# A change to a kernel

A Trainium2 kernel in Tile for eight cores. Each change is traced through the code before it is run; then its result is given, and at the end why.

## The inputs

From the reference program:

~~~python
kernel_name = 'mk_seq_preln_d1_jaxref_r8_4f601a'
_drawn_inputs = setup_float32
def setup_float32(seed: int=0):
    np.random.seed(seed)
    _w = jnp.asarray
    def _L0_attn_setup():
        import jax, jax.numpy as jnp
        import numpy as np
        DIM = 128
        B, T = (4, 512)
        CAP = 10.0
        EPS_N = 1e-06
        EPS_RMS = 1e-08
        def softcap(x, a=CAP):
            return a * jnp.tanh(x / a)
        key = jax.random.key(0)
        k1, k2 = jax.random.split(key)
        x = jax.random.normal(k1, (B, T, DIM), dtype=jnp.float32)
        W = jax.random.normal(k2, (DIM, 4 * DIM), dtype=jnp.float32) / np.sqrt(DIM)
        b = jnp.zeros((4 * DIM,), dtype=jnp.float32)
        input_bias = -jnp.ones((DIM,), dtype=jnp.float32)
        scale = jnp.ones((DIM,), dtype=jnp.float32)
        return {'x': x, 'W': W, 'b': b, 'input_bias': input_bias, 'scale': scale}
    _L0_attn_in = _L0_attn_setup()
    def _L0_ffn_setup():
        import jax, jax.numpy as jnp
        import numpy as np
        B, S, D, H, E, K, F = (1, 128, 128, 16, 8, 2, 512)
        def layernorm(x, g, b, eps=1e-05):
            m = x.mean(-1, keepdims=True)
            v = ((x - m) ** 2).mean(-1, keepdims=True)
            return (x - m) * jax.lax.rsqrt(v + eps) * g + b
        key = jax.random.key(0)
        ks = jax.random.split(key, 8)
        n = lambda k, shape, sc: jax.random.normal(k, shape, dtype=jnp.float32) * sc
        return {'x': n(ks[0], (B, S, D), 1.0), 'w_qkv': n(ks[1], (D, 3 * D), D ** (-0.5)), 'w_o': n(ks[2], (D, D), D ** (-0.5)), 'g1': jnp.ones((D,), jnp.float32), 'b1': jnp.zeros((D,), jnp.float32), 'wg': n(ks[3], (D, E), D ** (-0.5)), 'w1': n(ks[4], (E, D, F), D ** (-0.5)), 'bb1': jnp.zeros((E, F), jnp.float32), 'w2': n(ks[5], (E, F, D), F ** (-0.5)), 'bb2': jnp.zeros((E, D), jnp.float32), 'g2': jnp.ones((D,), jnp.float32), 'b2': jnp.zeros((D,), jnp.float32)}
    _L0_ffn_in = _L0_ffn_setup()
    _d = {'L0_attn_x': _L0_attn_in['x'], 'L0_attn_W': _L0_attn_in['W'], 'L0_attn_b': _L0_attn_in['b'], 'L0_attn_input_bias': _L0_attn_in['input_bias'], 'L0_attn_scale': _L0_attn_in['scale'], 'L0_ffn_w_qkv': _L0_ffn_in['w_qkv'], 'L0_ffn_w_o': _L0_ffn_in['w_o'], 'L0_ffn_g1': _L0_ffn_in['g1'], 'L0_ffn_b1': _L0_ffn_in['b1'], 'L0_ffn_wg': _L0_ffn_in['wg'], 'L0_ffn_w1': _L0_ffn_in['w1'], 'L0_ffn_bb1': _L0_ffn_in['bb1'], 'L0_ffn_w2': _L0_ffn_in['w2'], 'L0_ffn_bb2': _L0_ffn_in['bb2'], 'L0_ffn_g2': _L0_ffn_in['g2'], 'L0_ffn_b2': _L0_ffn_in['b2']}
    _x0 = _d['L0_attn_x']
    _d['L0_attn_x'] = jax.random.normal(jax.random.fold_in(jax.random.key(0), 1), (32, 256, 128), dtype=_x0.dtype)
    del _x0
    return _d
def setup_float32(seed=0):
    import zlib
    import numpy as np
    out = dict(_drawn_inputs(seed))
    spreads = {'L0_attn_b': (0.0, 0.1),
     'L0_attn_input_bias': (-1.0, 0.6),
     'L0_attn_scale': (1.0, 0.2),
     'L0_ffn_g1': (1.0, 0.2),
     'L0_ffn_b1': (0.0, 0.1),
     'L0_ffn_bb1': (0.0, 0.427),
     'L0_ffn_bb2': (0.0, 0.301),
     'L0_ffn_g2': (1.0, 0.2),
     'L0_ffn_b2': (0.0, 0.1)}
    factors = {}
    for name, (base, spread) in spreads.items():
        noise = np.random.default_rng([zlib.crc32(name.encode()), seed]).standard_normal(out[name].shape)
        drawn = base * np.exp(spread * noise) if base else spread * noise
        out[name] = jnp.asarray(drawn.astype(out[name].dtype))
    for name, factor in factors.items():
        out[name] = (out[name] * factor).astype(out[name].dtype)
    return out
def setup_inputs():
    return {k: jnp.asarray(v).astype(jnp.bfloat16) for k, v in setup_float32(0).items()}
~~~

## The kernel

This version passes the check below.

~~~python
import contextlib
from concourse import bass, mybir
from concourse.libnrt import PhysicalAddress, get_dma_mask_from_physical, logical_to_physical_core_id
from concourse.masks import make_identity
BF = mybir.dt.bfloat16
F32 = mybir.dt.float32
I32 = mybir.dt.int32
U32 = mybir.dt.uint32
ACT = mybir.ActivationFunctionType
OP = mybir.AluOpType
AX = mybir.AxisListType
LO, HI = 1e-30, 1e30
def input_shard_spec():
    return {"L0_attn_x": (("core_a", "core_b", "hbm"), None, None)}
def kernel(tc, ins, outs):
    nc = tc.nc
    x_d = ins["L0_attn_x"]
    out_d = outs[0]
    NB, S, D, E = 4, 256, 128, 8
    V, G, A, P, SY = nc.vector, nc.gpsimd, nc.scalar, nc.tensor, nc.sync
    def after(later, earlier):
        tc.add_manual_dep(later.ins, earlier.ins.name,
                          mybir.DependencyInfo(mybir.DependencyClass.NoSync, mybir.DependencyReason.DATA), reason="table order")
    es = contextlib.ExitStack()
    with es:
        cst = es.enter_context(tc.sbuf_pool(name="cst", bufs=1))
        wk = es.enter_context(tc.sbuf_pool(name="wk", bufs=2))
        per = es.enter_context(tc.sbuf_pool(name="per", bufs=1))
        front = es.enter_context(contextlib.ExitStack())
        front.enter_context(tc.block(name="front", schedule_with_timeline_sim=True))
        load_a = A.preload_act_table_set("natural_log_exp_and_others")
        x_n = per.tile([128, 8, D], BF, name="x_n")
        SY.dma_start(out=x_n[:, 0:2], in_=x_d[0].rearrange("(t p) d -> p t d", p=128))
        SY.dma_start(out=x_n[:, 2:4], in_=x_d[1].rearrange("(t p) d -> p t d", p=128))
        W = cst.tile([128, 512], BF, name="W")
        SY.dma_start(out=W[:], in_=ins["L0_attn_W"][:, :])
        SY.dma_start(out=x_n[:, 4:8], in_=x_d[2:4].rearrange("b (t p) d -> p (b t) d", p=128))
        rA = cst.tile([32, 128], BF, name="rA")
        G.memset(rA[:], 0.0)
        rB = cst.tile([64, 128], BF, name="rB")
        SY.dma_start(out=rA[1:5, :], in_=ins["L0_attn_b"][:].rearrange("(g d) -> g d", d=128))
        SY.dma_start(out=rA[0:1, :], in_=ins["L0_attn_input_bias"][:].unsqueeze(0))
        G.memset(rB[:], 0.0)
        SY.dma_start(out=rB[0:1, :], in_=ins["L0_attn_scale"][:].unsqueeze(0))
        SY.dma_start(out=rB[1:2, :], in_=ins["L0_ffn_g1"][:].unsqueeze(0))
        SY.dma_start(out=rB[2:3, :], in_=ins["L0_ffn_b1"][:].unsqueeze(0))
        SY.dma_start(out=rB[32:64, :], in_=ins["L0_ffn_bb1"][:, :].rearrange("e (c p) -> (e c) p", p=128))
        x_sb = per.tile([128, 8, D], BF, name="x_sb")
        SY.dma_start(out=x_sb[:].rearrange("p (b t) d -> p b (t d)", t=2), in_=x_d[:].rearrange("b (p t) d -> p b (t d)", t=2))
        wqkv = cst.tile([128, 384], BF, name="wqkv")
        SY.dma_start(out=wqkv[:], in_=ins["L0_ffn_w_qkv"][:, :])
        wo = cst.tile([128, 128], BF, name="wo")
        SY.dma_start(out=wo[:], in_=ins["L0_ffn_w_o"][:, :])
        wg = cst.tile([128, E], BF, name="wg")
        SY.dma_start(out=wg[:], in_=ins["L0_ffn_wg"][:, :])
        w1 = cst.tile([128, E, 512], BF, name="w1")
        w2 = cst.tile([128, E, 4, 128], BF, name="w2")
        for q in range(2):
            SY.dma_start(out=w1[:, 4 * q:4 * q + 4], in_=ins["L0_ffn_w1"][4 * q:4 * q + 4].rearrange("e d f -> d e f"))
            SY.dma_start(out=w2[:, 4 * q:4 * q + 4], in_=ins["L0_ffn_w2"][4 * q:4 * q + 4].rearrange("e (c f) d -> f e c d", f=128))
        bb2 = cst.tile([E, 128], BF, name="bb2")
        SY.dma_start(out=bb2[:], in_=ins["L0_ffn_bb2"][:, :])
        g2 = cst.tile([128, 128], BF, name="g2")
        SY.dma_start(out=g2[:], in_=ins["L0_ffn_g2"][:].partition_broadcast(128))
        b2 = cst.tile([128, 128], BF, name="b2")
        SY.dma_start(out=b2[:], in_=ins["L0_ffn_b2"][:].partition_broadcast(128))
        ident = cst.tile([128, 128], BF, name="ident")
        make_identity(nc, ident[:])
        mhalf = cst.tile([128, 8], F32, name="mhalf")
        G.memset(mhalf[:], -0.5)
        ebase = cst.tile([128, 4], F32, name="ebase")
        G.memset(ebase[:], 2.718281828459045)
        iota8 = cst.tile([128, E], I32, name="iota8")
        G.iota(iota8[:], pattern=[[1, E]], base=0, channel_multiplier=0)
        io8 = cst.tile([128, E], F32, name="io8")
        G.tensor_copy(out=io8[:], in_=iota8[:])
        ones1 = cst.tile([128, 1], BF, name="ones1")
        V.memset(ones1[:], 1.0)
        eps5 = cst.tile([128, 1], F32, name="eps5")
        V.memset(eps5[:], 1e-5)
        eps8 = cst.tile([128, 1], F32, name="eps8")
        V.memset(eps8[:], 1e-8)
        v9 = per.tile([128, 8, 16, 9], BF, name="v9")
        G.memset(v9[:], 1.0)
        hs = cst.tile([128, 2, 4], F32, name="hs")
        hm = cst.tile([128, 2, 4, 256], BF, name="hm")
        x1 = per.tile([128, 8, D], F32, name="x1")
        xn2 = per.tile([128, 8, D], BF, name="xn2")
        hT = per.tile([128, NB * S], BF, name="hT")
        wgt = per.tile([128, 8, E], F32, name="wgt")
        oN = per.tile([128, 8, D], BF, name="oN")
        acc = per.tile([128, 8, D], F32, name="acc")
        pcB = cst.tile([128, 64], F32, name="pcB")
        gb = cst.tile([128, 4], F32, name="gb")
        dscale = cst.tile([128, 128], BF, name="dscale")
        rd_all = per.tile([128, NB, 2, 16], F32, name="rd_all")
        GRP = ((0, 2), (2, 1), (3, 1))
        mine = [per.tile([128, 2 * n, D], BF, name="mine%d" % i) for i, (_, n) in enumerate(GRP)]
        every = [per.tile([128, 7, n, 2 * D], BF, name="every%d" % i) for i, (_, n) in enumerate(GRP)]
        ps = es.enter_context(tc.psum_pool(name="ps", bufs=2))
        ps1 = es.enter_context(tc.psum_pool(name="ps1", bufs=1))
        ex_i = []
        ylast, hook, tail, fresh = {}, {}, [False, None], {0, 1, 2, 3}
        h1_last, front_done = [None], []
        gates, lnx, last_g = [], [], [None]
        def v_(i):
            if tail[0]:
                if tail[1] is not None:
                    after(i, tail[1])
                tail[1] = i
            return i
        def stats(src, nm, aft=None):
            n = len(src)
            st = wk.tile([128, n, 6], F32, name=nm + "st")
            mv = wk.tile([128, n, 2], F32, name=nm + "mv")
            for t in range(n):
                i = v_(V.bn_stats(out=st[:, t], in_=src[t]))
                if aft is not None:
                    after(i, aft)
            for t in range(n):
                v_(V.bn_aggr(out=mv[:, t], in_=st[:, t]))
            return mv
        def rstd_pool(mv, nm):
            n = mv.shape[1]
            rs = wk.tile([128, n], F32, name=nm + "rs")
            ve = wk.tile([128, n], F32, name=nm + "ve")
            G.tensor_scalar(out=ve[:], in0=mv[:, :, 1], scalar1=1e-5, scalar2=1.0, op0=OP.add, op1=OP.mult)
            G.tensor_tensor(out=rs[:], in0=ve[:], in1=mhalf[:, 0:n], op=OP.pow)
            return rs
        def pow_act(src, power, eps, nm, scale=1.0, shape=(128, 2)):
            l = wk.tile(list(shape), F32, name=nm + "l")
            o = wk.tile(list(shape), F32, name=nm + "o")
            if eps is None:
                i = A.activation(out=l[:], in_=src, func=ACT.Ln, scale=scale)
            else:
                i = A.activation(out=l[:], in_=src, func=ACT.Ln, scale=scale, bias=eps[:, 0:1])
            j = A.activation(out=o[:], in_=l[:], func=ACT.Exp, scale=power)
            lnx.append((i, j))
            return o
        def col(ap, i):
            return ap[:, bass.ds(i, 1)].rearrange("p a d -> p (a d)")
        def unperm(ap):
            return ap.rearrange("d (t p) -> d p t", t=2)
        def tok(ap, t):
            return ap.rearrange("d (p t) -> d p t", t=2)[:, :, t]
        sg, h_v = {}, {}
        def ln1(b, mv, rs):
            xn = wk.tile([128, 2, D], BF, name="xn")
            for t in range(2):
                V.tensor_scalar(out=xn[:, t], in0=x_n[:, 2 * b + t], scalar1=mv[:, t, 0:1], scalar2=rs[:, t:t + 1], op0=OP.subtract, op1=OP.mult)
            xp = ps.tile([128, 256], BF, name="xp", tag="pa")
            for t in range(2):
                P.transpose(out=xp[:, t * 128:(t + 1) * 128], in_=xn[:, t], identity=ident[:])
            xnT = wk.tile([128, 256], BF, name="xnT")
            ev = V.tensor_copy(out=xnT[:], in_=xp[:])
            gA = ps.tile([128, 2, 256], F32, name="gA", tag="sc")
            gB = ps1.tile([128, 2, 256], F32, name="gB", tag=("nd", "pb")[b % 2])
            gp = {0: gA[:, 0], 1: gA[:, 1], 3: gB[:, 0], 2: gB[:, 1]}
            for g in (0, 1, 3, 2):
                P.matmul(gp[g], lhsT=W[:, g * 128:(g + 1) * 128], rhs=xnT[:], start=True, stop=True)
            r = []
            for g, s in ((0, 0.1), (1, 0.5), (3, 1.0), (2, 0.5)):
                o = wk.tile([128, 256], F32, name="g%d" % g, bufs=4)
                gates.append(A.activation(out=o[:], in_=gp[g], func=ACT.Tanh, scale=s, bias=gb[:, g:g + 1]))
                r.append(o)
                if g == 0:
                    Ei = wk.tile([128, 256], F32, name="Ei", bufs=4)
                    gates.append(A.activation(out=Ei[:], in_=o[:], func=ACT.Exp, scale=10.0))
                    r.append(Ei)
                elif g == 1:
                    F = wk.tile([128, 256], F32, name="F", bufs=4)
                    V.tensor_scalar(out=F[:], in0=o[:], scalar1=-0.5, scalar2=0.5, op0=OP.mult, op1=OP.add)
                    r.append(F)
            sg[b] = r
            return ev
        km_all = per.tile([128, NB, 4, 256], BF, name="km_all")
        qm_all = per.tile([128, NB, 4, 256], BF, name="qm_all")
        xT_all = per.tile([128, NB, 256], BF, name="xT_all")
        def pre_s(b):
            ti, Ei, tf, F, tz, to = sg[b]
            ET = wk.tile([128, 256], F32, name="ET", bufs=4)
            G.tensor_tensor(out=ET[:], in0=Ei[:], in1=tz[:], op=OP.mult)
            Mx = wk.tile([128, 256], F32, name="Mx")
            Nn = wk.tile([128, 256], F32, name="Nn", bufs=4)
            Cc = wk.tile([128, 256], F32, name="Cc")
            Co = wk.tile([128, 256], F32, name="Co", bufs=4)
            i0 = V.tensor_tensor_scan(out=Mx[:], data0=F[:], data1=Ei[:], initial=1.0, op0=OP.mult, op1=OP.max)
            i1 = V.tensor_tensor_scan(out=Nn[:], data0=F[:], data1=Ei[:], initial=0.0, op0=OP.mult, op1=OP.add)
            V.scalar_tensor_tensor(out=Nn[:], in0=Mx[:], scalar=1e-6, in1=Nn[:], op0=OP.mult, op1=OP.add)
            i2 = V.tensor_tensor_scan(out=Cc[:], data0=F[:], data1=ET[:], initial=0.0, op0=OP.mult, op1=OP.add)
            if b > 0:
                for i in (i0, i1, i2):
                    after(i, gate_v[min(b, 2)])
                og = wk.tile([128, 256], F32, name="og")
                A.activation(out=og[:], in_=to[:], func=ACT.Copy, scale=0.5, bias=0.5)
                G.tensor_tensor(out=Co[:], in0=og[:], in1=Cc[:], op=OP.mult)
                sg[b] += [Nn, Co]
                return
            V.scalar_tensor_tensor(out=Co[:], in0=to[:], scalar=1.0, in1=Cc[:], op0=OP.add, op1=OP.mult)
            rec = wk.tile([128, 256], F32, name="rec0", bufs=1)
            h = wk.tile([128, 256], BF, name="h")
            for q in range(2):
                z = slice(q * 128, (q + 1) * 128)
                V.reciprocal(out=rec[:, z], in_=Nn[:, z])
            for q in range(2):
                z = slice(q * 128, (q + 1) * 128)
                gate_v[1] = V.scalar_tensor_tensor(out=h[:, z], in0=Co[:, z], scalar=0.5, in1=rec[:, z], op0=OP.mult, op1=OP.mult)
            sg[b].append(h)
        gate_v = {}
        def pre_h(b):
            if b == 0:
                h = sg[b][-1]
            else:
                Nn, Co = sg[b][-2:]
                h = wk.tile([128, 256], BF, name="h")
                rec = pow_act(Nn[:], -1.0, None, "rn", shape=(128, 256))
                V.tensor_tensor(out=h[:], in0=Co[:], in1=rec[:], op=OP.mult)
            yield
            sq = wk.tile([128, 256], BF, name="sq")
            if b == 1:
                A.activation(out=sq[:], in_=h[:], func=ACT.Square)
            else:
                V.tensor_tensor(out=sq[:], in0=h[:], in1=h[:], op=OP.mult)
            hp = ps1.tile([128, 2, 136], F32, name="hp", tag="pb")
            for t in range(2):
                P.matmul(hp[:, t, 0:128], lhsT=tok(h[:], t), rhs=dscale[:], start=True, stop=True)
            for t in range(2):
                P.matmul(hp[:, t, 128:129], lhsT=tok(sq[:], t), rhs=ones1[:], start=True, stop=True)
            yield
            rinv = pow_act(hp[:, :, 128], -0.5, eps8, "ri", scale=1.0 / 128)
            for t in range(2):
                V.scalar_tensor_tensor(out=x1[:, 2 * b + t], in0=hp[:, t, 0:128], scalar=rinv[:, t:t + 1], in1=x_sb[:, 2 * b + t], op0=OP.mult, op1=OP.add)
        def pre_b(b):
            mv = stats([x1[:, 2 * b + t] for t in range(2)], "l2")
            rs = pow_act(mv[:, :, 1], -0.5, eps5, "l2r")
            for t in range(2):
                V.tensor_scalar(out=xn2[:, 2 * b + t], in0=x1[:, 2 * b + t], scalar1=mv[:, t, 0:1], scalar2=rs[:, t:t + 1], op0=OP.subtract, op1=OP.mult)
            yield
            xp2 = ps.tile([128, 256], BF, name="xp2", tag="pa")
            for t in range(2):
                P.transpose(out=xp2[:, t * 128:(t + 1) * 128], in_=xn2[:, 2 * b + t], identity=ident[:])
            xn2T = xT_all[:, b]
            V.tensor_copy(out=xn2T.rearrange("d (p t) -> d p t", t=2), in_=unperm(xp2[:]))
            qp = ps.tile([128, 256], F32, name="qp", tag="pa")
            kp = ps.tile([128, 256], F32, name="kp", tag="pa")
            for g, o in enumerate((qp, kp)):
                P.matmul(o[:], lhsT=wqkv[:, g * 128:(g + 1) * 128], rhs=xn2T, start=True, stop=True)
            vp = (ps1 if b == 0 else ps).tile([128, 2, 128], F32, name="vp", tag="nd" if b == 0 else "pa")
            for t in range(2):
                P.matmul(vp[:, t], lhsT=xn2T[:, t * 128:(t + 1) * 128], rhs=wqkv[:, 256:384], start=True, stop=True)
            qT = wk.tile([128, 256], BF, name="qT")
            V.tensor_copy(out=qT[:], in_=qp[:])
            for z in range(2):
                m = slice(2 * z, 2 * z + 2)
                i = V.tensor_tensor(out=qm_all[:, b, m], in0=hm[:, 0, m], in1=qT[:].unsqueeze(1).to_broadcast([128, 2, 256]), op=OP.mult)
            vo, vi = v9[:, 2 * b:2 * b + 2, :, 0:8], vp[:].rearrange("p t (h i) -> p t h i", i=8)
            if b == 0:
                gate_v[2] = i
                for j in range(4):
                    A.activation(out=km_all[:, b, j], in_=kp[:], func=ACT.Copy, scale=hs[:, 1, j:j + 1])
                    if j == 0:
                        A.activation(out=vo, in_=vi, func=ACT.Copy)
            else:
                kT = wk.tile([128, 256], BF, name="kT")
                A.activation(out=kT[:], in_=kp[:], func=ACT.Copy)
                V.tensor_tensor(out=km_all[:, b], in0=hm[:, 1], in1=kT[:].unsqueeze(1).to_broadcast([128, 4, 256]), op=OP.mult)
                yield
                V.tensor_copy(out=vo, in_=vi)
            yield
        def norm_o(o, rd, nd):
            V.reciprocal(out=rd, in_=nd[:, :, :, 8])
            V.tensor_tensor(out=o.rearrange("p t (h i) -> p t h i", i=8), in0=nd[:, :, :, 0:8],
                            in1=rd.unsqueeze(3).to_broadcast([128, 2, 16, 8]), op=OP.mult)
        def av(b, nd, hd, first, blocks):
            for lhsT, kt, qt in blocks:
                P.matmul(nd[:, qt, hd], lhsT=lhsT, rhs=v9[:, 2 * b + kt, hd], start=first, stop=False, skip_group_check=True)
                first = False
        def attn(b):
            qv, km = qm_all[:, b].rearrange("p m (t q) -> p t m q", t=2), km_all[:, b]
            nd = ps1.tile([128, 2, 16, 9], F32, name="nd")
            prev = None
            for u in range(9):
                if u < 8:
                    j, m = u // 2, 2 * (u % 2)
                    sc = ps.tile([128, 8, 128], F32, name="sc", tag="sc")
                    P.matmul(sc[:, 0:4], lhsT=km[:, j, 0:128], rhs=qv[:, :, m:m + 2], start=True, stop=True)
                    P.matmul(sc[:, 4:6], lhsT=km[:, j, 128:256], rhs=qv[:, 1, m:m + 2], start=True, stop=True)
                    pr = wk.tile([128, 3, 2, 128], BF, name="pr", bufs=6)
                    A.activation(out=pr[:], in_=sc[:, 0:6].rearrange("p (c h) q -> p c h q", h=2), func=ACT.Exp, scale=8 ** -0.5)
                    dv = pr[:, 0:3:2]
                    G.affine_select(out=dv, in_=dv, pattern=[[0, 2], [0, 2], [1, 128]], compare_op=OP.is_ge, fill=0.0, base=0, channel_multiplier=-1)
                    yield
                if u > 0:
                    for j in range(2):
                        av(b, nd, 2 * u - 2 + j, u == 1 and j == 0, ((prev[:, 0, j], 0, 0), (prev[:, 1, j], 0, 1), (prev[:, 2, j], 1, 1)))
                prev = pr
            norm_o(oN[:, 2 * b:2 * b + 2], rd_all[:, b], nd)
            yield
        def attn_exact(b):
            with tc.For_i(0, 4, 1) as m:
                nd = ps1.tile([128, 2, 4, 9], F32, name="nd")
                qx = wk.tile([128, 256], BF, name="qx", bufs=1)
                V.tensor_copy(out=qx[:].unsqueeze(1), in_=qm_all[:].rearrange("p b m q -> p (b m) q")[:, bass.ds(4 * b + m, 1)])
                kx = wk.tile([128, 4, 256], BF, name="kx", bufs=1)
                V.tensor_copy(out=kx[:].unsqueeze(1), in_=km_all[:, bass.ds(b, 1)])
                vx = wk.tile([128, 2, 4, 9], BF, name="vx", bufs=1)
                for j in range(4):
                    V.tensor_copy(out=vx[:, :, j], in_=v9[:, bass.ds(2 * b, 2)].rearrange("p t h i -> p t (h i)")[:, :, bass.ds(36 * j + 9 * m, 9)])
                for j in range(4):
                    for qt in range(2):
                        n = 128 * (qt + 1)
                        sc = ps1.tile([128, 256], F32, name="scx", tag="pb")
                        P.matmul(sc[:, 0:n], lhsT=qx[:, qt * 128:qt * 128 + 128], rhs=kx[:, j, 0:n], start=True, stop=True)
                        sx = wk.tile([128, 256], F32, name="sx")
                        V.tensor_scalar_mul(sx[:, 0:n], sc[:, 0:n], 8 ** -0.5)
                        G.affine_select(out=sx[:, 0:n], in_=sx[:, 0:n], pattern=[[-1, n]], compare_op=OP.is_ge, fill=-3.0e38, base=128 * qt, channel_multiplier=1)
                        nm = wk.tile([128, 1], F32, name="nm")
                        V.tensor_reduce(out=nm[:], in_=sx[:, 0:n], axis=AX.X, op=OP.max, negate=True)
                        px = wk.tile([128, 256], BF, name="px")
                        A.activation(out=px[:, 0:n], in_=sx[:, 0:n], func=ACT.Exp, bias=nm[:, 0:1])
                        tp = ps1.tile([128, 256], BF, name="tp", tag="pb")
                        for kt in range(qt + 1):
                            P.transpose(out=tp[:, kt * 128:(kt + 1) * 128], in_=px[:, kt * 128:(kt + 1) * 128], identity=ident[:])
                        pt = wk.tile([128, 256], BF, name="ptx")
                        V.tensor_copy(out=pt[:, 0:n], in_=tp[:, 0:n])
                        for kt in range(qt + 1):
                            P.matmul(nd[:, qt, j], lhsT=pt[:, kt * 128:(kt + 1) * 128], rhs=vx[:, kt, j],
                                     start=(j == 0 and qt == 0), stop=False, skip_group_check=True)
                rdx = wk.tile([128, 2, 4], F32, name="rdx")
                V.reciprocal(out=rdx[:], in_=nd[:, :, :, 8])
                ox = wk.tile([128, 2, 4, 8], BF, name="ox")
                V.tensor_tensor(out=ox[:], in0=nd[:, :, :, 0:8], in1=rdx[:].unsqueeze(3).to_broadcast([128, 2, 4, 8]), op=OP.mult)
                for j in range(4):
                    V.tensor_copy(out=oN[:, bass.ds(2 * b, 2), bass.ds(32 * j + 8 * m, 8)], in_=ox[:, :, j])
        def post(b, tag="pb"):
            tp = ps1.tile([128, 256], BF, name="otp", tag=tag)
            for t in range(2):
                P.transpose(out=tp[:, t * 128:(t + 1) * 128], in_=col(oN, 2 * b + t), identity=ident[:])
            oT = wk.tile([128, 256], BF, name="oT")
            V.tensor_copy(out=oT[:], in_=tp[:])
            wp = ps1.tile([128, 2, 128], F32, name="wp", tag=tag)
            for t in range(2):
                P.matmul(wp[:, t], lhsT=tok(col(xT_all, b), t), rhs=ident[:], start=True, stop=False)
                P.matmul(wp[:, t], lhsT=tok(oT[:], t), rhs=wo[:], start=False, stop=True)
            yield
            mv = stats([wp[:, t] for t in range(2)], "l3")
            rs = rstd_pool(mv, "l3")
            zz = wk.tile([128, 2, D], BF, name="zz")
            for t in range(2):
                V.tensor_scalar(out=zz[:, t], in0=wp[:, t], scalar1=mv[:, t, 0:1], scalar2=rs[:, t:t + 1], op0=OP.subtract, op1=OP.mult)
            yield
            zp = ps1.tile([128, 256], BF, name="zp", tag=tag)
            for t in range(2):
                P.transpose(out=zp[:, t * 128:(t + 1) * 128], in_=zz[:, t], identity=ident[:])
            V.tensor_scalar(out=hT[:, bass.ds(b * 256, 256)], in0=zp[:], scalar1=pcB[:, 1:2], scalar2=pcB[:, 2:3], op0=OP.mult, op1=OP.add)
            yield
        def route(q, pool=None, tag="pb", later=False, add=False):
            lp = (pool or ps1).tile([128, 4, E], F32, name="lp", tag=tag)
            for t in range(4):
                P.matmul(lp[:, t], lhsT=hT[:, bass.ds(q * 512 + t * 128, 128)], rhs=wg[:], start=True, stop=True)
            lg = wk.tile([128, 4, E], F32, name="lg")
            V.tensor_copy(out=lg[:], in_=lp[:])
            mx = wk.tile([128, 4, 8], F32, name="mx")
            ix = wk.tile([128, 4, 8], U32, name="ix")
            for t in range(4):
                V.max(out=mx[:, t], in_=lg[:, t])
            for t in range(4):
                V.max_index(out=ix[:, t], in_max=mx[:, t], in_values=lg[:, t])
            df = wk.tile([128, 4], F32, name="df")
            V.tensor_tensor(out=df[:], in0=mx[:, :, 1], in1=mx[:, :, 0], op=OP.subtract)
            ex = wk.tile([128, 4], F32, name="ex")
            ex_i.append(G.tensor_tensor(out=ex[:], in0=ebase[:], in1=df[:], op=OP.pow))
            fx = wk.tile([128, 4, 2], F32, name="fx")
            V.tensor_copy(out=fx[:], in_=ix[:, :, 0:2])
            m1 = wk.tile([128, 4, E], F32, name="m1")
            m2 = wk.tile([128, 4, E], F32, name="m2")
            wv = wk.tile([128, 4, 2], F32, name="wv")
            iob = io8[:].unsqueeze(1).to_broadcast([128, 4, E])
            V.tensor_tensor(out=m1[:], in0=iob, in1=fx[:, :, 0:1].to_broadcast([128, 4, E]), op=OP.is_equal)
            V.tensor_tensor(out=m2[:], in0=iob, in1=fx[:, :, 1:2].to_broadcast([128, 4, E]), op=OP.is_equal)
            yield
            V.tensor_scalar_add(wv[:, :, 0], ex[:], 1.0)
            V.reciprocal(out=wv[:, :, 0], in_=wv[:, :, 0])
            V.tensor_tensor(out=wv[:, :, 1], in0=ex[:], in1=wv[:, :, 0], op=OP.mult)
            V.tensor_tensor(out=m1[:], in0=m1[:], in1=wv[:, :, 0:1].to_broadcast([128, 4, E]), op=OP.mult)
            V.tensor_tensor(out=m2[:], in0=m2[:], in1=wv[:, :, 1:2].to_broadcast([128, 4, E]), op=OP.mult)
            V.tensor_tensor(out=wgt[:, bass.ds(4 * q, 4)], in0=m1[:], in1=m2[:], op=OP.add)
            wbb = wk.tile([128, 4, E], BF, name="wbb")
            V.tensor_tensor(out=wbb[:], in0=m1[:], in1=m2[:], op=OP.add)
            if add:
                yield
            wtp = ps1.tile([E, 512], BF, name="wtp", tag="pb")
            for t in range(4):
                i = P.transpose(out=wtp[:, t * 128:(t + 1) * 128], in_=wbb[:, t], identity=ident[:])
                if later:
                    after(i, ylast[1])
            wgtT = wk.tile([E, 512], BF, name="wgtT")
            V.tensor_copy(out=wgtT[:], in_=wtp[:])
            yield
            ini = ps1.tile([128, 4, 128], F32, name="ini", tag="pb")
            for t in range(4):
                i = P.matmul(ini[:, t], lhsT=hT[:, bass.ds(q * 512 + t * 128, 128)], rhs=ident[:], start=(t == 0), stop=False, skip_group_check=True)
                if later:
                    after(i, ylast[2])
            for t in range(4):
                P.matmul(ini[:, t], lhsT=wgtT[:, t * 128:(t + 1) * 128], rhs=bb2[:], start=False, stop=(t == 3), skip_group_check=True)
            if add:
                V.tensor_tensor(out=acc[:, 4 * q:4 * q + 4], in0=acc[:, 4 * q:4 * q + 4], in1=ini[:], op=OP.add)
            else:
                V.tensor_copy(out=acc[:, bass.ds(4 * q, 4)], in_=ini[:])
            yield
        def moe(units, pre=False, hold=0):
            steps, k = [], 0
            ylast.clear()
            for (t0, n, e) in units:
                for c in range(4):
                    steps.append((t0, n, e, c))
            h1s, yps = {}, {}
            def down(i):
                t0, n, e, c = steps[i]
                if c == 0:
                    ys = []
                    for g in range(0, n, 4):
                        tag = ytags[0]
                        ytags.append(ytags.pop(0))
                        pool = ps if tag == "pa" else ps1
                        ys.append(pool.tile([128, 4, 128], F32, name="yp", tag=tag))
                    yps[i // 4] = ys
                ys, h1 = yps[i // 4], h1s[i // 4]
                for t in range(n):
                    ylast[i] = P.matmul(ys[t // 4][:, t % 4], lhsT=h1[:, c, t * 128:(t + 1) * 128], rhs=w2[:, e, c], start=(c == 0 and t % 4 == 0), stop=(c == 3), skip_group_check=True)
                if c == 3:
                    for t in range(n):
                        if t0 + t in fresh:
                            fresh.remove(t0 + t)
                            V.tensor_scalar(out=acc[:, t0 + t], in0=ys[t // 4][:, t % 4], scalar1=wgt[:, t0 + t, e:e + 1], scalar2=None, op0=OP.mult)
                            continue
                        v_(V.scalar_tensor_tensor(out=acc[:, t0 + t], in0=ys[t // 4][:, t % 4], scalar=wgt[:, t0 + t, e:e + 1], in1=acc[:, t0 + t], op0=OP.mult, op1=OP.add))
                        if (t0 + t, e) in hook:
                            next(hook[(t0 + t, e)])
            slots = []
            for i, (t0, n, e, c) in enumerate(steps):
                w = n * 128
                if (c * w) % 1024 == 0:
                    slots.append((t0, w, e, c, max(1, 1024 // w)))
            hqs = []
            def up(again=None):
                k = len(hqs) if again is None else again
                if k == len(slots):
                    return
                t0, w, e, c, m = slots[k]
                if again is None:
                    hqs.append(ps.tile([128, 1024], F32, name="hq", tag="sc"))
                with contextlib.ExitStack() as hp_:
                  if not front_done:
                    hp_.enter_context(tc.high_priority(120))
                  for j in range(m):
                    for z in range(0, w, 512):
                        zz = min(512, w - z)
                        P.matmul(hqs[k][:, j * w + z:j * w + z + zz], lhsT=w1[:, e, (c + j) * 128:(c + j + 1) * 128], rhs=hT[:, t0 * 128 + z:t0 * 128 + z + zz], start=True, stop=True)
            if pre:
                up()
                up()
                yield up
            i = nd_ = 0
            for k, (t0, w, e, c0, m) in enumerate(slots):
                while w == 256 and nd_ < i:
                    down(nd_)
                    nd_ += 1
                while len(hqs) < min(k + 2, len(slots)):
                    up()
                for j in range(m):
                    c = c0 + j
                    if c == 0:
                        h1_last[0] = h1s[i // 4] = wk.tile([128, 4, w], BF, name="h1_%d" % w, bufs=2 if w == 1024 else 3)
                    last_g[0] = A.activation(out=h1s[i // 4][:, c], in_=hqs[k][:, j * w:(j + 1) * w], func=ACT.Gelu_apprx_tanh, bias=pcB[:, 32 + 4 * e + c:33 + 4 * e + c])
                    while nd_ <= min(i - (1 if w == 256 else 2), len(steps) - hold - 1):
                        down(nd_)
                        nd_ += 1
                    i += 1
                    yield
            for i in range(nd_, len(steps)):
                if i == len(steps) - hold:
                    yield
                down(i)
            yield
        def expert_again(e, c):
            i = 4 * e + c
            w1e = wk.tile([128, 128], BF, name="w1e", bufs=1)
            V.tensor_copy(out=w1e[:].unsqueeze(1), in_=w1[:].rearrange("p e (c f) -> p (e c) f", c=4)[:, bass.ds(i, 1)])
            w2e = wk.tile([128, 128], BF, name="w2e", bufs=1)
            V.tensor_copy(out=w2e[:].unsqueeze(1), in_=w2[:].rearrange("p e c d -> p (e c) d")[:, bass.ds(i, 1)])
            be = wk.tile([128, 1], F32, name="be", bufs=1)
            V.tensor_copy(out=be[:], in_=pcB[:, bass.ds(i + 32, 1)])
            we = wk.tile([128, 4, 1], F32, name="we", bufs=1)
            V.tensor_copy(out=we[:], in_=wgt[:, 0:4, bass.ds(e, 1)])
            h1 = wk.tile([128, 512], BF, name="h1x", bufs=1)
            yp = ps1.tile([128, 4, 128], F32, name="yp", tag="nd")
            hq = ps1.tile([128, 512], F32, name="hqx", tag="pb")
            P.matmul(hq[:], lhsT=w1e[:], rhs=hT[:, 0:512], start=True, stop=True)
            A.activation(out=h1[:], in_=hq[:], func=ACT.Gelu_apprx_tanh, bias=be[:])
            for t in range(4):
                P.matmul(yp[:, t], lhsT=h1[:, t * 128:(t + 1) * 128], rhs=w2e[:], start=(t == 0), stop=True, skip_group_check=True)
            for t in range(4):
                V.scalar_tensor_tensor(out=acc[:, t], in0=yp[:, t], scalar=we[:, t], in1=acc[:, t], op0=OP.mult, op1=OP.add)
        def fin(g):
            b0, nb = GRP[g]
            ts = range(2 * b0, 2 * (b0 + nb))
            n = len(ts)
            u = wk.tile([128, n, D], F32, name="u%d" % n)
            mv = stats([acc[:, t] for t in ts], "l4%d" % n)
            if g == 2:
                rs = pow_act(mv[:, :, 1], -0.5, eps5, "l4r")
            else:
                rs = rstd_pool(mv, "l4%d" % n)
            if g == 0:
                for i, t in enumerate(ts):
                    V.tensor_scalar(out=u[:, i], in0=acc[:, t], scalar1=mv[:, i, 0:1], scalar2=rs[:, i:i + 1], op0=OP.subtract, op1=OP.mult)
                G.tensor_tensor(out=u[:], in0=u[:], in1=g2[:].unsqueeze(1).to_broadcast([128, n, D]), op=OP.mult)
                G.tensor_tensor(out=mine[g][:], in0=u[:], in1=x1[:, ts[0]:ts[0] + n], op=OP.add)
                return
            for i, t in enumerate(ts):
                v_(V.scalar_tensor_tensor(out=u[:, i], in0=acc[:, t], scalar=mv[:, i, 0:1], in1=g2[:], op0=OP.subtract, op1=OP.mult))
            yield
            for i, t in enumerate(ts):
                v_(V.scalar_tensor_tensor(out=mine[g][:, i], in0=u[:, i], scalar=rs[:, i:i + 1], in1=x1[:, t], op0=OP.mult, op1=OP.add))
        def send(cc, g):
            sem = cc.sems[g]
            for arm in tc.SwitchCoreId([mybir.EngineType.Pool]):
                rank, node = arm.logical % 8, arm.node_id_4
                phys = [logical_to_physical_core_id(arm.logical - rank + r, node) for r in range(8)]
                dst = PhysicalAddress.from_phys(phys[0], node_id=node)
                masks = [get_dma_mask_from_physical(p_, phys[0]) for p_ in phys]
                if rank:
                    cc.remote_dma(every[g][:, rank - 1], mine[g][:].rearrange("p (b t) d -> p b (t d)", t=2),
                                  remote_sem=sem, pid=dst.pnc, routing_id=dst.rid, dma_engine_mask=masks[rank])
                else:
                    if g == 0:
                        cc.wait_entry_barrier(synchronizes=[])
                    cc.wait_inc(sem, sum(bin(m).count("1") for m in masks[1:]), acquire=[every[g][:]])
        def store(g):
            b0, nb = GRP[g]
            o = out_d.rearrange("(r b) (p t) d -> b p r (t d)", b=4, t=2)
            SY.dma_start(out=out_d[b0:b0 + nb].rearrange("b (p t) d -> p b (t d)", t=2), in_=mine[g][:].rearrange("p (b t) d -> p b (t d)", t=2))
            for i in range(nb):
                SY.dma_start(out=o[b0 + i, :, 1:8], in_=every[g][:, :, i])
        def inter(main, *sides):
            sides = [s for s in sides if s is not None]
            for _ in main:
                for s in sides:
                    next(s, None)
            for s in sides:
                for _ in s:
                    pass
        def run(*gs):
            for g in gs:
                for _ in g:
                    pass
        def chain(*gs):
            for g in gs:
                yield from g
        def first(g, n):
            for _ in range(n):
                yield next(g)
        mv0 = stats([x_n[:, t] for t in range(2)], "l1a")
        rs0 = pow_act(mv0[:, :, 1], -0.5, eps5, "l1a")
        mvs = {1: stats([x_n[:, 2 + t] for t in range(2)], "l11")}
        rss = {1: pow_act(mvs[1][:, :, 1], -0.5, eps5, "l1b")}
        load_s = A.preload_act_table_set("exp_and_others")
        for i, j in lnx:
            after(i, load_a)
            after(load_s, j)
        pt = ps.tile([128, 32], BF, name="pt", tag="pa")
        P.transpose(out=pt[:], in_=rA[:], identity=ident[0:32, 0:32])
        pcA = cst.tile([128, 8], F32, name="pcA")
        V.tensor_copy(out=pcA[:], in_=pt[:, 0:8])
        V.tensor_scalar(out=gb[:, 0:1], in0=pcA[:, 0:1], scalar1=pcA[:, 1:2], scalar2=0.1, op0=OP.add, op1=OP.mult)
        V.tensor_scalar_mul(gb[:, 1:3], pcA[:, 2:4], 0.5)
        V.tensor_copy(out=gb[:, 3:4], in_=pcA[:, 4:5])
        ln1(0, mv0, rs0)
        for b in range(2, 4):
            mvs[b] = stats([x_n[:, 2 * b + t] for t in range(2)], "l1%d" % b)
            rss[b] = rstd_pool(mvs[b], "l1%d" % b)
        for b in range(1, 4):
            ln1(b, mvs[b], rss[b])
        pre_s(0)
        pt2 = ps.tile([128, 64], BF, name="pt2", tag="pa")
        P.transpose(out=pt2[:], in_=rB[:], identity=ident[0:64, 0:64])
        V.tensor_copy(out=pcB[:], in_=pt2[:])
        V.tensor_scalar_mul(dscale[:], ident[:], pcB[:, 0:1])
        run(pre_h(0))
        for g_ in gates:
            after(g_, load_s)
        load6 = A.preload_act_table_set("natural_log_exp_and_others")
        for g_ in gates:
            after(load6, g_)
        V.tensor_reduce(out=hs[:, 0], in_=ident[:].rearrange("p (j m i) -> p m j i", j=4, m=4, i=8), axis=AX.XY, op=OP.add)
        V.tensor_reduce(out=hs[:, 1], in_=ident[:].rearrange("p (j i) -> p j i", j=4), axis=AX.X, op=OP.add)
        for i in range(2):
            V.tensor_copy(out=hm[:, i], in_=hs[:, i].unsqueeze(2).to_broadcast([128, 4, 256]))
        n_ = len(lnx)
        run(pre_b(0))
        pre_s(1)
        run(pre_h(1), pre_b(1))
        pre_s(2)
        run(pre_h(2))
        pre_s(3)
        run(attn(0))
        run(pre_b(2), pre_h(3))
        inter(attn(1), post(0))
        run(pre_b(3))
        r0 = route(0, ps, "pa", add=True)
        inter(attn(2), chain(post(1), first(r0, 2)))
        inter(attn(3), post(2))
        for i, j in lnx[n_:]:
            after(i, load6)
        EH = 4
        ytags = ["pa"]
        ok = wk.tile([128, 2], F32, name="ok")
        okb = wk.tile([128, 2], BF, name="okb")
        fp = ps1.tile([1, 2], F32, name="fp", tag="pb")
        for i, bs in enumerate((range(0, 3), range(3, 4))):
            lim = wk.tile([128, 2], F32, name="lim")
            r_ = rd_all[:, bs[0]:bs[-1] + 1]
            V.tensor_reduce(out=lim[:, 0:1], in_=r_, axis=AX.XYZ, op=OP.max)
            V.tensor_reduce(out=lim[:, 1:2], in_=r_, axis=AX.XYZ, op=OP.min)
            V.tensor_scalar(out=ok[:, i:i + 1], in0=lim[:, 1:2], scalar1=LO, scalar2=1.0, op0=OP.is_ge, op1=OP.mult)
            V.scalar_tensor_tensor(out=okb[:, i:i + 1], in0=lim[:, 0:1], scalar=HI, in1=ok[:, i:i + 1], op0=OP.is_le, op1=OP.mult)
        P.matmul(fp[:], lhsT=ones1[:], rhs=okb[:], start=True, stop=True)
        flag = wk.tile([1, 1], I32, name="flag")
        fsb = wk.tile([1, 2], F32, name="fsb")
        V.tensor_copy(out=fsb[:], in_=fp[:])
        V.tensor_tensor(out=flag[:], in0=fsb[:, 0:1], in1=fsb[:, 1:2], op=OP.add)
        with tc.high_priority(400):
            safe = nc.values_load(flag[0:1, 0:1], min_val=0, max_val=256)
        run(post(3, "nd"))
        W0 = E - 1
        half1 = [e for e in range(E) if not EH <= e < W0]
        wide = moe([(0, 8, e) for e in range(EH, W0)] + [(0, 4, e) for e in range(W0, E)] + [(4, 4, e) for e in half1[:-2]] + [(t, 2, e) for t in (4, 6) for e in half1[-2:]], True)
        narrow = moe([(0, 4, e) for e in range(EH)], hold=4)
        for i in range(4 * EH - 4):
            next(narrow)
            if i == 10:
                run(r0)
        for _ in range(5):
            next(narrow)
        again, h1_ = next(wide), h1_last[0]
        front.close()
        front_done.append(True)
        with tc.If(safe < 256):
            with tc.For_i(0, NB, 1) as b:
                attn_exact(b)
                run(post(b))
            run(route(0))
            with tc.For_i(0, EH - 1, 1) as e:
                with tc.For_i(0, 4, 1) as c:
                    expert_again(e, c)
            for c in range(4):
                hq = ps1.tile([128, 512], F32, name="hqx", tag="pb")
                P.matmul(hq[:], lhsT=w1[:, EH - 1, c * 128:(c + 1) * 128], rhs=hT[:, 0:512], start=True, stop=True)
                A.activation(out=h1_[:, c], in_=hq[:], func=ACT.Gelu_apprx_tanh, bias=pcB[:, 28 + 4 * EH + c:29 + 4 * EH + c])
            again(0)
            again(1)
            A.preload_act_table_set("gelu_apprx_tanh_and_others")
        ytags[:] = ["pa", "nd", "pa", "pb"]
        r1 = route(1, later=True)
        next(r1)
        for i in range(4):
            next(wide)
            if i == 1:
                run(narrow)
        next(r1)
        next(wide)
        run(r1)
        for q in range(2):
            i = G.tensor_tensor(out=x1[:, 4 * q:4 * q + 4], in0=x1[:, 4 * q:4 * q + 4], in1=b2[:].unsqueeze(1).to_broadcast([128, 4, 128]), op=OP.add)
            after(i, ex_i[-1])
        for t_ in every:
            after(G.memset(t_[:], 0.0), ex_i[-1])
        for _ in range(4 * (W0 - EH) - 5):
            next(wide)
        with tc.collective(replica_groups=[list(range(8))], shared_outs=[t_[:] for t_ in every], sems=3) as cc:
            for _ in range(4 * (E - W0) + 2):
                next(wide)
            run(fin(0))
            send(cc, 0)
            store(0)
            for _ in range(19):
                next(wide)
            tail[0] = True
            f1 = fin(1)
            next(f1)
            for _ in range(4):
                next(wide)
            run(f1)
            send(cc, 1)
            store(1)
            n_ = len(lnx)
            f2 = fin(2)
            hook[(7, half1[-1])] = f2
            for _ in range(3):
                next(wide)
            load_f = A.preload_act_table_set("natural_log_exp_and_others")
            after(load_f, last_g[0])
            run(wide, f2)
            for i, j in lnx[n_:]:
                after(i, load_f)
            send(cc, 2)
            store(2)
~~~

## The check

Each version is built for the chip and then run in the instruction-level simulator with its race detector on. The run must end, and the outputs must be finite and agree with the reference within bounds. A version can fail by a data race, a semaphore race, a deadlock, NaN or inf, wrong values, a read of memory that it has not written, or a refusal by the build. The simulator fills memory that was never written with NaN and refuses most reads of bytes that still belong to an earlier tile. Tile gives a tile its slot at its first write; tiles of one tag take their slots in the order in which the code first writes them, while other ready work may be reordered; a deadlock over slots is found when the kernel is built.

## Change 1, to the kernel above

~~~diff
--- before.py
+++ after.py
@@ -101,7 +101,7 @@
         ps1 = es.enter_context(tc.psum_pool(name="ps1", bufs=1))
         ex_i = []
         ylast, hook, tail, fresh = {}, {}, [False, None], {0, 1, 2, 3}
-        h1_last, front_done = [None], []
+        h1_last, front_done = {}, []
         gates, lnx, last_g = [], [], [None]
         def v_(i):
             if tail[0]:
@@ -472,7 +472,9 @@
                 for j in range(m):
                     c = c0 + j
                     if c == 0:
-                        h1_last[0] = h1s[i // 4] = wk.tile([128, 4, w], BF, name="h1_%d" % w, bufs=2 if w == 1024 else 3)
+                        h1s[i // 4] = wk.tile([128, 4, w], BF, name="h1_%d" % w, bufs=2 if w == 1024 else 3)
+                        if not pre:
+                            h1_last[e] = h1s[i // 4]
                     last_g[0] = A.activation(out=h1s[i // 4][:, c], in_=hqs[k][:, j * w:(j + 1) * w], func=ACT.Gelu_apprx_tanh, bias=pcB[:, 32 + 4 * e + c:33 + 4 * e + c])
                     while nd_ <= min(i - (1 if w == 256 else 2), len(steps) - hold - 1):
                         down(nd_)
@@ -637,14 +639,15 @@
         W0 = E - 1
         half1 = [e for e in range(E) if not EH <= e < W0]
         wide = moe([(0, 8, e) for e in range(EH, W0)] + [(0, 4, e) for e in range(W0, E)] + [(4, 4, e) for e in half1[:-2]] + [(t, 2, e) for t in (4, 6) for e in half1[-2:]], True)
-        narrow = moe([(0, 4, e) for e in range(EH)], hold=4)
+        narrow = moe([(0, 4, e) for e in range(EH)], hold=8)
         for i in range(4 * EH - 4):
             next(narrow)
             if i == 10:
-                run(r0)
+                with tc.high_priority(150):
+                    run(r0)
         for _ in range(5):
             next(narrow)
-        again, h1_ = next(wide), h1_last[0]
+        again = next(wide)
         front.close()
         front_done.append(True)
         with tc.If(safe < 256):
@@ -652,13 +655,14 @@
                 attn_exact(b)
                 run(post(b))
             run(route(0))
-            with tc.For_i(0, EH - 1, 1) as e:
+            with tc.For_i(0, EH - 2, 1) as e:
                 with tc.For_i(0, 4, 1) as c:
                     expert_again(e, c)
-            for c in range(4):
-                hq = ps1.tile([128, 512], F32, name="hqx", tag="pb")
-                P.matmul(hq[:], lhsT=w1[:, EH - 1, c * 128:(c + 1) * 128], rhs=hT[:, 0:512], start=True, stop=True)
-                A.activation(out=h1_[:, c], in_=hq[:], func=ACT.Gelu_apprx_tanh, bias=pcB[:, 28 + 4 * EH + c:29 + 4 * EH + c])
+            for e in range(EH - 2, EH):
+                for c in range(4):
+                    hq = ps1.tile([128, 512], F32, name="hqx", tag="pb")
+                    P.matmul(hq[:], lhsT=w1[:, e, c * 128:(c + 1) * 128], rhs=hT[:, 0:512], start=True, stop=True)
+                    A.activation(out=h1_last[e][:, c], in_=hq[:], func=ACT.Gelu_apprx_tanh, bias=pcB[:, 32 + 4 * e + c:33 + 4 * e + c])
             again(0)
             again(1)
             A.preload_act_table_set("gelu_apprx_tanh_and_others")
~~~

### Trace

1. The hunks in order.
 - `h1_last` becomes a dict.
 - In `moe`, an `h1_512` tile is recorded under its expert, only for `not pre` (narrow).
 - `narrow` gets `hold=8` in place of 4, so more of its `down` steps run after the `If`. These touch tags `pa` and `nd` through `ytags`.
 - `run(r0)` is traced under `high_priority(150)`.
 - `again = next(wide)` drops `h1_`.
 - In the `If`, the loop over `expert_again` shrinks to `EH - 2`, and experts 2 and 3 rebuild their h1 through `hqx` (tag `pb`).

2. Does the narrow generator still stop where the caller expects? There are 4 units with 4 steps each, so 16 steps. With w=512 the slots sit at c=0 and c=2, m=2, and there are 16 yields in the main loop. `down` runs while `nd_ <= min(i - 2, 16 - 8 - 1)`. At i=2 that is down(0), at i=5 down(3), at i=9 down(7), and from i=10 nothing. After the loop nd_=8, and `if i == len(steps) - hold` holds at 8, so the 17th yield comes there. The caller makes 12 + 5 = 17 calls. The count agrees, and `down(8)` to `down(15)` are left for `run(narrow)`.

3. Do three buffers of `h1_512` suffice? Expert 0 takes slot 0, 1 slot 1, 2 slot 2, and 3 needs slot 0 at i=12. The readers of expert 0, down(0) to down(3), are traced by i=5, so slot 0 is released. Experts 2 and 3 stay in slots 2 and 0. The wide units use `h1_1024` first; their own `h1_512` tiles come after `run(narrow)` in the code. No conflict here.

4. Does the fallback match the held experts? On the unsafe path `run(route(0))` rewrites `acc[0:4]`. `expert_again` then adds experts 0 and 1, the two whose downs were already done, and experts 2 and 3 have only their h1 rewritten, with bias `pcB[:, 32 + 4 * e + c]`: column 40 for e=2, c=0, and 44 for e=3, c=0. For e=3 the old form gave 28 + 16 = 44, the same. `h1_last` holds keys 0 to 3, and the wide generator writes none because `pre` is true. The sums match.

5. Is `run(r0)` under priority harmful? At i == 10 it adds `ini` to `acc[0:4]`, whose fresh writes came from down(3) at i=5. Its data edges are unchanged; only its rank alters.

6. Which tags do the held downs take? Before the `If`, `ytags = ["pa"]`, so experts 0 and 1 use `pa`. After it, `ytags[:] = ["pa", "nd", "pa", "pb"]`. `next(r1)` traces `lp` in `pb`. Then `next(wide)` runs at i=0 and i=1 of wide; `nd_ <= i - 2` gives no down. At the caller's i == 1 comes `run(narrow)`.
 - down(8), c=0: takes `pa`; the list becomes nd, pa, pb, pa.
 - down(12), c=0: takes `nd`; the list becomes pa, pb, pa, nd.
 With hold=4 only one tag was taken here, leaving nd, pa, pb, pa.

7. Next comes wide's i=2, down(0), for unit (0, 8, 4). `for g in range(0, n, 4)` makes two tiles: tokens 0..3 in `pa`, tokens 4..7 in `pb`. Formerly these were `nd` and `pa`. `pb` belongs to `ps1`, `bufs=1`, and r1 needs `pb` for `wtp` and `ini`. Does the order of first writes close a circle?

8. The tracing order from there:
 - wide i=2: down(0) first writes the `pb` `yp` (after `lp`).
 - wide i=3: down(1).
 - `next(r1)`: `wtp` in `pb`, its transposes also `after(i, ylast[1])`.
 - `next(wide)`, i=4: down(2).
 - `run(r1)`: `ini` in `pb`, then `V.tensor_copy(out=acc[:, bass.ds(4 * q, 4)], in_=ini[:])` with q=1, writing `acc[:, 4:8]`.
 - later, wide i=5: down(3), c == 3, with the evacuation.
 So the single `pb` slot passes lp → yp → wtp → ini.

9. When is that `yp` released? Its last readers are the evacuations in down(3), `v_(V.scalar_tensor_tensor(out=acc[:, t0 + t], in0=ys[t // 4][:, t % 4], ..., in1=acc[:, t0 + t], ...))` for tokens 4..7. `fresh` was {0,1,2,3}, emptied by narrow, so tokens 4..7 take this accumulating form and read `acc[:, 4..7]`. The previous writer of that range in the code is r1's `tensor_copy` from `ini`, so the evacuation must wait on that copy.

10. The chain: `yp` evacuation waits for the `acc` copy; the copy waits for the `ini` matmuls; these wait for the `pb` slot, which `wtp` holds before them (and `ini` reads `wgtT`, copied from `wtp`); `wtp` waits for the `pb` slot held by `yp`; `yp` is released only after its evacuation. Could the scheduler run `wtp` before `yp`? Tiles of one tag are first written in code order, and the `yp` write in down(0) precedes the `wtp` transposes; the latter are also ordered after `ylast[1]`, the last matmul of wide's down(1). No escape remains.

11. Could another slot serve? `ps1` has one buffer for `pb`. The later rotation and the tail (`hook`, `fin`) come after this point and do not loosen it. The semaphores of the collective are untouched.

12. Weighing: the fallback, the h1 slots and the generator counts hold. The shifted `ytags` rotation puts wide's tokens 4..7 in `pb`, ahead of the r1 tiles that must first initialise `acc[:, 4:8]`. That circle is in the slot and data edges on every schedule, so the forecast is a deadlock found when the kernel is built.

Verdict before the run: it deadlocks (chance of passing: 3 in 100).

### Result

The version deadlocked.

~~~text
concourse.bass_interp.DeadlockException: Deadlock detected!
Tile wtp_1725 (needed by I-1726, InstMatmult from kernel.py::394) is waiting for a slot of tag 'pb' of pool 'ps1' (bufs=1); all of that tag's slots are held by yp_1696.
Tile yp_2535 (needed by I-2536, InstMatmult from kernel.py::431) is waiting for a slot of tag 'nd' of pool 'ps1' (bufs=1); all of that tag's slots are held by yp_1785.
Tile yp_2686 (needed by I-2687, InstMatmult from kernel.py::431) is waiting for a slot of tag 'pa' of pool 'ps' (bufs=2); all of that tag's slots are held by yp_2567, yp_2631.
If the tiles on a line above must be live at the same time, raise bufs= for their tag or give some of them another tag.
Core 0, ins I-1727, InstMatmult from kernel.py::394 deadlocked waiting for instruction I-1726, InstMatmult from kernel.py::394 to start in instruction I-1727
Core 0, ins I-1728, InstMatmult from kernel.py::394 deadlocked waiting for instruction I-1727, InstMatmult from kernel.py::394 to start in instruction I-1728
Core 0, ins I-1731, InstTensorCopy from kernel.py::398 deadlocked waiting for instruction I-1728, InstMatmult from kernel.py::394 to complete in instruction I-1731
Core 0, ins I-1731, InstTensorCopy from kernel.py::398 deadlocked waiting for instruction I-1727, InstMatmult from kernel.py::394 to complete in instruction I-1731
Core 0, ins I-1731, InstTensorCopy from kernel.py::398 deadlocked waiting for instruction I-1726, InstMatmult 
~~~

## Trying a fix

Step 10 found it: `wtp_1725` waits for `pb`, held by `yp_1696`, the wide tile for tokens 4..7 in step 7. `yp_2535` and `yp_2686` are likely stalled behind it. `hold=8` shifts the rotation; `ytags` must start one place earlier so that wide again receives `nd`, `pa`.

~~~diff
--- before.py
+++ after.py
@@ -667,5 +667,5 @@
             again(1)
             A.preload_act_table_set("gelu_apprx_tanh_and_others")
-        ytags[:] = ["pa", "nd", "pa", "pb"]
+        ytags[:] = ["pb", "pa", "nd", "pa"]
         r1 = route(1, later=True)
         next(r1)
~~~

Narrow's experts 2 and 3 take `pb` and `pa`, and wide then starts from nd, pa, pb, pa, as before the change. The new `pb` order is lp, narrow yp, wtp, ini. That narrow yp is evacuated into `acc[0:4]`, which needs nothing from r1, so the circle is open. The remaining risk is a fault hidden in the rebuilt h1 tiles or the raised priority of `r0`; steps 3 to 5 make it small. Chance of passing: 90 in 100.

The patched version passed the check.

The run confirms that the rotated list lets the version build and pass; it does not test the hunks apart, and the patched version was not run on a chip. The patch cures the fault and keeps every hunk of change 1. Expert 2's `yp` now takes the one `pb` slot between `lp` and `wtp`, so `wtp` also waits for the evacuation of that tile. Leaving both narrow tiles in `pa`, with the rotation for wide set after `run(narrow)`, is another place to mend.

## Why change 1 failed

The deciding rule, from the statement of the check, is that tiles of one tag are first written in code order. A tile in a one-buffer tag must therefore be releasable without any tile written after it in that tag. Before the change, `hold=4` let only expert 3 draw a tag after the reset of `ytags`, so the first wide unit took `nd` and `pa`, and `pb` was next drawn after r1's `ini`.

On a chip. The build stops while the instructions are being ordered, so no program exists and nothing reaches a chip.

The trace in hindsight. The deciding steps 6 to 10 hold: steps 6 and 7 ran the rotation by hand, and steps 8 to 10 closed the circle. The message does not name the expert of the tile that holds `pb`, so that assignment rests on the trace's count. The patched version keeps the three `h1_512` buffers, the fallback loops and `high_priority(150)`, so the closures of steps 3, 4 and 5 met no objection in its run. The printed results do not show whether the fallback arm's values on an unsafe flag were exercised.

To carry over. When a change moves more work past a point where a shared tag rotation is reset, rerun the rotation by hand. Check whether the tiles that hold all of a tag's slots (a single tile where the tag has one buffer) now come ahead of a tile of that tag whose result their own release must wait for.
